# A change to a kernel

A Trainium2 kernel in raw Bass. Each change is traced through the code before it is run; then its result is given, and at the end why.

## The inputs

From the reference program:

~~~python
kernel_name = 'mk_xattn_ffn_d4_seqx_r8_6f2d93'
~~~

The reference program's inputs, by name, type and shape:

~~~text
x: float32 [1, 1024, 128]
ctx_1024: float32 [1, 6404, 128]
mask_BxSxS2_bf1: bool [1, 1024, 6404]
L0_xattn_Wq: float32 [128, 128]
L0_xattn_bq: float32 [128]
L0_xattn_Wk: float32 [128, 128]
L0_xattn_bk: float32 [128]
L0_xattn_Wv: float32 [128, 128]
L0_xattn_bv: float32 [128]
L0_xattn_Wo: float32 [128, 128]
L0_xattn_bo: float32 [128]
L0_ffn_w_gate: float32 [128, 8]
L0_ffn_c_fc: float32 [8, 128, 384]
L0_ffn_c_proj: float32 [8, 192, 128]
L1_xattn_W_q: float32 [128, 128]
L1_xattn_b_q: float32 [128]
L1_xattn_W_k: float32 [128, 128]
L1_xattn_b_k: float32 [128]
L1_xattn_W_v: float32 [128, 128]
L1_xattn_b_v: float32 [128]
L1_xattn_W_out: float32 [128, 128]
L1_xattn_b_out: float32 [128]
L1_ffn_norm_w: float32 [128]
L1_ffn_router_w: float32 [128, 8]
L1_ffn_w1: float32 [8, 128, 256]
L1_ffn_w3: float32 [8, 128, 256]
L1_ffn_w2: float32 [8, 256, 128]
L2_xattn_Wq: float32 [128, 128]
L2_xattn_Wk: float32 [128, 128]
L2_xattn_Wv: float32 [128, 128]
L2_xattn_Wo: float32 [128, 128]
L2_ffn_router_w: float32 [128, 8]
L2_ffn_router_b: float32 [8]
L2_ffn_expert_up: float32 [8, 512, 128]
L2_ffn_expert_down: float32 [8, 128, 512]
L3_xattn_W_q: float32 [128, 128]
L3_xattn_b_q: float32 [128]
L3_xattn_W_k: float32 [128, 128]
L3_xattn_b_k: float32 [128]
L3_xattn_W_v: float32 [128, 128]
L3_xattn_b_v: float32 [128]
L3_xattn_W_o: float32 [128, 128]
L3_xattn_b_o: float32 [128]
L3_ffn_Wr: float32 [8, 128]
L3_ffn_br: float32 [8]
L3_ffn_Wl1: float32 [8, 128, 512]
L3_ffn_bl1: float32 [8, 512]
L3_ffn_Wl2: float32 [8, 256, 128]
L3_ffn_bl2: float32 [8, 128]
L3_ffn_biases_N: float32 [8]
~~~

## The kernel

This version passes the check below. Parts that the changes do not touch are left out, as marked.

~~~python
from collections import namedtuple
from contextlib import ExitStack
import concourse.bass as bass
from concourse import mybir
ALU = mybir.AluOpType
ACT = mybir.ActivationFunctionType
AX = mybir.AxisListType
F32 = mybir.dt.float32
F16 = mybir.dt.float16
U32 = mybir.dt.uint32
U16 = mybir.dt.uint16
U8 = mybir.dt.uint8
I32 = mybir.dt.int32
P = 128
D = 128
T = 1024
NT = T // P
KEYS = 6404
HEADS, DH = 16, 8
HG = 4
NG = HEADS // HG
ROWS = P // HG
STACK = 3 * DH
QB = 512
QT = QB // P
KT = -(-KEYS // P)
CH = 512
NCH = -(-KEYS // CH)
VC = DH + 1
M_ROW = 3 * DH
M_SCALE = 64.0
SCALE = float(DH) ** -0.5
E = 8
CAPACITY = 512
MASKED = 32768.0
M_LEAST = -16384.0
FOLD = 4
FOLDS = 5
PIECES = QT * HG
RING = 4
CTX_RING = 3
W_RING = 3
H_RING = 4
HALVES = [[(qt, c, 2 * half + j) for qt in range(QT) for c in range(NCH) for j in range(2)] for half in range(2)]
ITEMS = HALVES[0] + HALVES[1]
MASK_N = KEYS * T // P // 2 // PIECES
assert MASK_N * 2 * PIECES * P == KEYS * T and 257 * MASK_N < 1 << 24
K_PIECES = [(0, 16), (16, 32), (32, 48), (48, KT)]
FFN = [dict(fs=96, nk=2, gated=True, loops=1, alpha=1.0, beta=0.0),
# ... lines 50 to 52 left out
def keys_of(kt):
    return min(P, KEYS - kt * P)
def chunk_of(c):
    return min(CH, KEYS - c * CH)
def chunk(c):
    return slice(c * CH, c * CH + chunk_of(c))
def tiles_of(c):
    return range(4 * c, min(4 * c + 4, KT))
def softmax(l):
    return l != 2
def unit(u):
    return u // 2, u % 2
def phase(p):
    return p // 8, p // NG % 2, p % NG
def by_dve(u, lp):
    return u in (3, 4, 7)
Step = namedtuple("Step", "eng what key")
SEM_OF = dict(score="score", av="av", max="mx", flipmax="mx", oT="mx", exp="exp", red="red", finc="red", norm="red")
GROUP = dict(PE="bgP", ACT="bgA", DVE="bgV", POOL="bgG")
DMAS = dict(kload=4, ctx=1, wexp=2, cwput=1, cwget=1, kput=3, wattn=5, wo=2, wffn=2, out=1)
SIDE = ("max", "flipmax", "oT", "oflip", "oproj", "xT", "logit", "count", "cwT", "up", "down", "yT", "kv", "qproj")
SIDE_RING = 3
def last_use(what, key):
    if what in ("max", "flipmax", "oT", "oflip", "oproj", "xT", "logit", "count", "cwT", "yT", "qproj"):
# ... lines 77 to 89 left out
def raises(s):
    l = s.key[0] // 2 if s.what.startswith("route") else 0
    if (s.eng, s.what) == ("POOL", "gateb"):
        return 2
    return {"routea": 4 if l == 3 else 3, "routeb": 6, "routec": 11 if l == 0 else 6, "routed": 3 if l == 0 else 1,
            "bqs": 2, "b1s": 2, "ksplit": 2}.get(s.what, 1)
# ... lines 96 to 121 left out
    def more(s):
        return {("wffn", 1): 1, ("wffn", 2): 1, ("wffn", 3): 3}.get((s.what, s.key[0]), 0) - (s.what == "wffn")
# ... lines 124 to 136 left out
    def of(self, eng):
        return [s for s in self.steps if s.eng == eng]
    def sem(self, what, *key):
        return self.where[what, key][:2] if (what, key) in self.where else (None, 0)
    def before(self, what, *key):
        name, n, k = self.where[what, key]
        return n - k
def kv_steps(l):
    out = []
    for c in range(NCH):
        out.append((1, Step("SP", "ctx", (l, c))))
        out.append((8, Step("PE", "kv", (l, c, 0))))
        out.append((0, Step("ACT", "kc", (l, c))))
        out.append((0, Step("POOL", "ksplit", (l, c))))
        out.append((8, Step("PE", "kv", (l, c, 1))))
        out.append((0, Step("ACT", "vc", (l, c))))
        out.append((2, Step("SP", "kput", (l, c))))
    return out
def norm_steps(u, tag):
    out = []
    if tag in ("f", "a"):
        out += [(2, Step("DVE", "sum", (u, tag))), (1, Step("DVE", "mean", (u, tag))), (1, Step("POOL", "center", (u, tag)))]
    out += [(1, Step("POOL", "square", (u, tag))), (7, Step("DVE", "sumsq", (u, tag))), (1, Step("DVE", "var", (u, tag))),
            (1, Step("ACT", "root", (u, tag))), (5, Step("DVE", "rstd", (u, tag))), (1, Step("POOL", "scale", (u, tag)))]
    if tag[0] == "r":
        out += [(1, Step("POOL", "weight", (u, tag)))]
    return out
def flip_steps(u, tag):
    return [(8, Step("PE", "xT", (u, tag))), (1, Step("ACT", "xTc", (u, tag)))]
def pass_steps(u, lp):
    l, b = unit(u)
    f = FFN[l]
    out = [(6, Step("PE", "logit", (u, lp))), (3, Step("DVE", "routea", (u, lp))), (2, Step("DVE", "routeb", (u, lp))),
           (3, Step("ACT", "rexp", (u, lp))), (6, Step("DVE", "routec", (u, lp)))]
    if l == 0:
        out.append((6, Step("PE", "count", (u, lp))))
    out += [(2, Step("DVE", "routed", (u, lp))), (4, Step("PE", "cwT", (u, lp))), (1, Step("ACT", "cwTc", (u, lp))),
            (2, Step("SP", "cwput", (u, lp)))]
    for k in range(W_RING):
        out.append((0, Step("SP", "wexp", (u, lp, k))))
    out.append((0, Step("SP", "cwget", (u, lp, 0))))
    if f["gated"] and l != 3:
# ... lines 179 to 181 left out
    def down(k, c):
        out.append((1, Step("PE", "down", (u, lp, k, c))))
        if c == n - 1:
            if by_dve(u, lp):
                out.append((3, Step("DVE", "ysum", (u, lp, k))))
            else:
                out.append((0, Step("ACT", "yc", (u, lp, k))))
                out.append((0, Step("POOL", "ysum", (u, lp, k))))
            if k + W_RING < E:
                out.append((0, Step("SP", "wexp", (u, lp, k + W_RING))))
# ... lines 192 to 254 left out
def placed(at, steps, taken):
    out = []
    for gap, s in steps:
        at += gap
        if s is not None and s.eng == "PE":
            at += (1 - at) % 4
            while at in taken:
                at += 4
            taken.add(at)
        if s is not None:
            out.append((at, s))
    return out
def loads(u):
    l, b = unit(u)
    out = []
    if b:
        if l + 2 < 4:
            out += [(2, Step("SP", "wattn", (l + 2,))), (0, Step("DVE", "bqs", (l + 2,)))]
        if l + 1 < 4:
            out.append((0, Step("SP", "wo", (l + 1,))))
        out.append((0, Step("SP", "wffn", (l,))))
        if l == 3:
            out.append((0, Step("DVE", "b1s", (l,))))
    return out
COST = dict(red=0.62, resid=0.7, sum=0.7, sumsq=0.7, yadd=0.7, norm=0.35, rden=0.3, finc=0.7, fina=0.3, finb=0.2, routea=1.6, routeb=1.2,
            routec=1.6, routed=0.4, gatea=0.7, gateb=0.7, ysum=0.7)
Q = 4 * KT
LEAD = 12
# ... lines 283 to 311 left out
    back.sort(key=lambda x: x[0])
    def window(p):
        return max(first * Q, (p - 1) * Q - LEAD), p * Q - LEAD
# ... lines 315 to 318 left out
    def find(half, t, most):
        nonlocal spent
        a, e = window(p)
        for _ in range(most):
            if done[half] < len(HALVES[0]) and (t >= e - 8 or spent < total * (t + 1 - a) / (e - 8 - a)):
                i = half * len(HALVES[0]) + done[half]
                out.append(Step("PE", "max", (p, i)))
                out.append(Step("DVE", "red", (p, i)))
                done[half] += 1
                spent += COST["red"]
# ... lines 329 to 362 left out
def plain(steps):
    return [s for gap, s in steps if s is not None]
def opening_steps():
    taken = set()
    both = placed(0, finish_steps(-2), taken) + placed(60, finish_steps(-1), taken) + placed(6, kv_steps(0), taken)
    both.sort(key=lambda x: x[0])
    out = [s for at, s in both]
    for p in range(2):
        out += [Step("SP", "kload", (p, i)) for i in range(len(K_PIECES))]
    out += [Step("POOL", "fill", (0,)), Step("POOL", "fill", (1,))]
    return out
class Chain:
    def __init__(self, engine, sem, n=0):
        self.engine, self.sem, self.n, self.first = engine, sem, n, n
    def after(self):
        if self.n > self.first:
            self.engine.wait_ge(self.sem, self.n)
        return self.engine
    def did(self, instruction):
        instruction.then_inc(self.sem, 1)
        self.n += 1
def build(nc, A, out):
    ctx = ExitStack()
    with ctx:
        def sb(name, shape, dt=F32):
            return ctx.enter_context(nc.sbuf_tensor(name, shape, dt))
        pe, act, dve, pool, sp = nc.tensor, nc.scalar, nc.vector, nc.gpsimd, nc.sync
        S = ctx.enter_context(nc.psum_tensor("scores", [P, 4, CH], F32))
        MX = ctx.enter_context(nc.psum_tensor("side", [P, 3, CH], F32))
        AV = ctx.enter_context(nc.psum_tensor("av", [P, CH], F32))
        Y = MX[:, 2, :]
        xs = sb("xs", [P, NT, D])
        xn = sb("xn", [P, QT, D])
        xnT = sb("xnT", [P, QB])
        sq = sb("sq", [P, QT, D])
        zs = sb("zs", [P, QT, D])
        stat = sb("stat", [P, 4, QT])
        K = [sb("KA", [P, KEYS], F16), sb("KB", [P, KEYS], F16)]
        V = [sb("VA", [P, KT, HEADS, VC]), sb("VB", [P, KT, HEADS, VC])]
        ctxc = sb("ctxc", [P, CTX_RING, CH])
        Qst = sb("Qst", [P, NG, T], F16)
        QP = [sb(f"QP{i}", [P, QB], F16) for i in range(3)]
        prob = sb("prob", [P, RING, 2 * QB])
        kb32 = sb("kb32", [P, 2, CH])
        hi16 = sb("hi16", [P, 2, CH], F16)
        lo16 = sb("lo16", [P, 2, CH], F16)
        mpart = sb("mpart", [P, QT, HG, NCH])
        mm = sb("mm", [P, QT, HG])
        Mx = sb("Mx", [P, QT, HG, ROWS])
        oS = sb("oS", [P, QB])
        o_tok = sb("o_tok", [P, QT, D])
        rden = sb("rden", [P, QT, HG])
        cst = sb("cst", [P, 3])
        ident = sb("ident", [P, P])
        upper = sb("upper", [P, P])
        ones = sb("ones", [P, P])
# ... lines 419 to 428 left out
        kst = nc.dram_tensor("kstacks", [2, NG, HG, STACK, KEYS], F16, kind="Internal").ap()
        cwd = nc.dram_tensor("weights", [E, QB], F32, kind="Internal").ap()
# ... lines 431 to 472 left out
        sem = {n: ctx.enter_context(nc.semaphore("s_" + n)) for n in names}
        cleared = range(min(h.num for h in sem.values()), max(h.num for h in sem.values()) + 1)
        assert len(cleared) == len(sem)
        d_const = ctx.enter_context(nc.semaphore("d_const"))
        consts = 0
        def rows(h):
            return slice(ROWS * h, ROWS * h + ROWS)
        def block(b):
            return slice(b * QB, b * QB + QB)
        def tiles(b):
            return slice(b * QT, b * QT + QT)
        def barrier():
            nc.all_engine_barrier(sems_to_clear=cleared)
        def broadcast(ap, shape):
            return ap.broadcast_to(shape)
        def waiter(engine):
            seen = {}
            def wait_ge(name, n):
                if n > seen.get(name, 0):
                    engine.wait_ge(sem[name], n)
                    seen[name] = n
            return wait_ge
        def state_of(u):
            l, b = unit(u)
            return zs[:] if l == 1 else xs[:, tiles(b), :]
        def last_pass(u):
            return FFN[unit(u)[0]]["loops"] - 1
        def pair_of(o, *key):
            i = 2 * (o.pair[key] % 2)
            return S[:, i:i + 2, :]
        def bank_of(o, what, *key):
            return MX[:, o.bank[what, key], :]
        def tensor(o):
            wait_ge = waiter(pe)
            def pair_free(*key):
                n = o.pair[key]
                if n >= 2:
                    wait_ge(*o.sem("exp", *o.pairs[n - 2]))
                return pair_of(o, *key)
            def bank_free(what, *key):
                if o.before_it[what, key]:
                    used, k = o.before_it[what, key]
                    wait_ge(*o.sem(used, *k))
                return bank_of(o, what, *key)
            for s in o.of("PE"):
# ... lines 518 to 585 left out
                elif s.what == "xT":
                    u, tag = s.key
                    bank = bank_free("xT", u, tag)
                    wait_ge(*o.sem("weight" if tag[0] == "r" else "scale", u, tag))
                    if u == -1:
                        wait_ge(*o.sem("xTc", -2, "a"))
# ... lines 592 to 668 left out
        def scalar(o):
            wait_ge = waiter(act)
            r = 0
            for s in o.of("ACT"):
                if s.what == "exp":
                    p, kt, half = s.key
                    l = phase(p)[0]
                    n = keys_of(kt)
                    e = 2 * (p * KT + kt) + half
                    wait_ge(*o.sem("score", p, kt, half))
                    if r >= RING:
                        wait_ge("av", (r - RING) // 2 + 1)
                    r += 1
                    pair = pair_of(o, p, kt, half)[0:n]
                    act.activation(prob[0:n, e % RING, :], pair.rearrange("p a b -> p (a b)"),
                                   ACT.Exp if softmax(l) else ACT.Sigmoid, scale=SCALE).then_inc(sem["exp"], 1)
                elif s.what == "drain":
                    p, = s.key
                    wait_ge(*o.sem("av", p, KT - 1))
                    wait_ge(*o.sem("oT", p - 1))
                    act.activation(oS[:], AV[:], ACT.Copy).then_inc(sem["bgA"], 1)
                elif s.what == "oflipc":
                    wait_ge(*o.sem("oflip", *s.key))
                    act.activation(xnT[:], bank_of(o, "oflip", *s.key), ACT.Copy).then_inc(sem["bgA"], 1)
                elif s.what == "root":
                    wait_ge(*o.sem("var", *s.key))
                    act.activation(stat[:, 2, :], stat[:, 1, :], ACT.Sqrt).then_inc(sem["bgA"], 1)
                elif s.what == "xTc":
                    wait_ge(*o.sem("xT", *s.key))
                    act.activation(xnT[:], bank_of(o, "xT", *s.key), ACT.Copy).then_inc(sem["bgA"], 1)
                elif s.what == "rexp":
                    wait_ge(*o.sem("routeb", *s.key))
                    act.activation(t2[:], t1[:], ACT.Exp).then_inc(sem["bgA"], 1)
                elif s.what == "cwTc":
                    u, lp = s.key
                    wait_ge(*o.sem("cwT", u, lp))
                    act.activation(cwT, bank_of(o, "cwT", u, lp)[0:E, :], ACT.Copy, scale=0.5 if FFN[unit(u)[0]]["gated"] else 1.0).then_inc(sem["bgA"], 1)
                elif s.what == "tanh":
                    u, lp, k, j = s.key
                    l = unit(u)[0]
                    fs, ch = FFN[l]["fs"], 2 * k + j
                    wait_ge(*o.sem("up", u, lp, k, j))
                    if l == 3:
                        wait_ge(*o.sem("b1s", 3))
                    if ch >= 2:
                        wait_ge(*o.sem("gatea" if by_dve(u, lp) else "gateb", u, lp, k - 1, j))
                    act.activation(tb[0:fs, ch % 2, :], bank_of(o, "up", u, lp, k, j)[0:fs, :], ACT.Tanh, scale=0.5,
                                   bias=b1h[:, k, j:j + 1] if l == 3 else 0.0).then_inc(sem["bgA"], 1)
                elif s.what == "ac":
                    u, lp, k, j = s.key
# ... lines 719 to 723 left out
                    act.activation(ag[0:fs, ch % 2, 0, :], bank_of(o, "up", u, lp, k, j)[0:fs, :], ACT.Identity if l == 3 else ACT.Copy,
                                   bias=b1[:, k, j:j + 1] if l == 3 else 0.0).then_inc(sem["bgA"], 1)
                elif s.what == "gc":
                    u, lp, k, j = s.key
# ... lines 728 to 732 left out
                    act.activation(ag[0:fs, ch % 2, 1, :], bank_of(o, "up", u, lp, k, nk + j)[0:fs, :], ACT.Identity if l == 3 else ACT.Copy,
                                   bias=b1[:, k, nk + j:nk + j + 1] if l == 3 else 0.0).then_inc(sem["bgA"], 1)
                elif s.what == "upc":
                    u, lp, k, j = s.key
                    wait_ge(*o.sem("up", u, lp, k, j))
                    wait_ge(*o.sem("gelu", u, lp, k - 1))
                    act.activation(ag[:, j // 2, j % 2, :], bank_of(o, "up", u, lp, k, j), ACT.Copy).then_inc(sem["bgA"], 1)
                elif s.what == "gelu":
                    u, lp, k = s.key
                    wait_ge(*o.sem("upc", u, lp, k, 3))
                    wait_ge(*o.sem("down", u, lp, k - 1, 3))
                    act.activation(hT[:], ag[:].rearrange("p a b c -> p (a b) c"), ACT.Gelu).then_inc(sem["bgA"], 1)
                elif s.what == "yc":
                    u, lp, k = s.key
                    wait_ge(*o.sem("down", u, lp, k, FFN[unit(u)[0]]["nk"] - 1))
                    wait_ge(*o.sem("ysum", u, lp, k - 2))
                    act.activation(yb[:, k % 2, :], bank_of(o, "down", u, lp, k), ACT.Copy).then_inc(sem["bgA"], 1)
                elif s.what == "qsplit":
                    u, g = s.key
# ... lines 752 to 755 left out
                    act.activation(q16[:, g, :], bank, ACT.Identity, bias=bq[l % 2][:, 1, g:g + 1], scale=gamma)
                    act.activation(q32[:, g, :], bank, ACT.Identity, bias=bq[l % 2][:, 0, g:g + 1], scale=beta).then_inc(sem["bgA"], 1)
                elif s.what == "kc":
                    l, c = s.key
# ... lines 760 to 763 left out
                    else:
                        wait_ge(*o.sem("ksplit", l - 1, NCH - 2 + c))
                    act.activation(kb32[:, c % 2, 0:w], bank_of(o, "kv", l, c, 0)[:, 0:w], ACT.Identity, bias=bk[l % 2][:]).then_inc(sem["bgA"], 1)
                elif s.what == "vc":
                    l, c = s.key
                    bank, kts = bank_of(o, "kv", l, c, 1), tiles_of(c)
                    wait_ge(*o.sem("kv", l, c, 1))
                    for part in ([t for t in kts if keys_of(t) == P], [t for t in kts if keys_of(t) < P]):
                        if part:
                            a, k, n = part[0], len(part), keys_of(part[0])
                            src = bank[0:n, (a % 4) * P:(a % 4 + k) * P].rearrange("p (k h c) -> p k h c", k=k, h=HEADS)
                            last = act.activation(V[l % 2][0:n, a:a + k, :, 0:DH], src, ACT.Copy)
                    last.then_inc(sem["bgA"], 1)
        def vector(o):
            wait_ge = waiter(dve)
            full = [P, QT, E]
            for s in o.of("DVE"):
# ... lines 781 to 786 left out
                elif s.what == "fina":
                    for half in range(2):
                        wait_ge(*o.sem("red", *s.key, (half + 1) * len(HALVES[0]) - 1))
                    dve.tensor_reduce(mm[:], mpart[:], AX.X, ALU.max).then_inc(sem["bgV"], 1)
                elif s.what == "finb":
                    wait_ge(*o.sem("fina", *s.key))
                    wait_ge(*o.sem("flipmax", s.key[0] - 1))
                    dve.tensor_scalar(Mx[:, :, :, M_ROW], mm[:], -1.0 / M_SCALE, None, ALU.mult).then_inc(sem["bgV"], 1)
                elif s.what == "finc":
                    p, = s.key
                    wait_ge(*o.sem("flipmax", p))
                    dve.tensor_tensor(QP[p % 3][:], QP[p % 3][:], bank_of(o, "flipmax", p), ALU.add).then_inc(sem["red"], 1)
                elif s.what == "rden":
                    p, = s.key
                    wait_ge(*o.sem("oT", p))
                    wait_ge(*o.sem("norm", p - 1))
                    o_heads = bank_of(o, "oT", p).rearrange("p (q h c) -> p q h c", q=QT, h=HG)
                    dve.reciprocal(rden[:], o_heads[:, :, :, DH]).then_inc(sem["bgV"], 1)
                elif s.what == "norm":
                    p, = s.key
# ... lines 807 to 814 left out
                    else:
                        dve.tensor_copy(dst, o_heads).then_inc(sem["red"], 1)
                elif s.what == "resid":
                    u, = s.key
                    x = xs[:, tiles(u % 2), :]
                    wait_ge(*o.sem("boadd", u))
                    wait_ge(*o.sem("oproj", u))
                    dve.tensor_tensor(x, x, bank_of(o, "oproj", u).rearrange("p (t d) -> p t d", d=D), ALU.add).then_inc(sem["bgV"], 1)
                elif s.what == "sum":
                    u, tag = s.key
                    l, b = unit(u)
                    if u >= 0:
                        if tag == "f":
                            wait_ge(*o.sem("resid", u))
                        elif l == 1:
                            wait_ge(*o.sem("zadd", u))
                        else:
                            wait_ge(*o.sem("yadd", u, last_pass(u)))
                    dve.tensor_reduce(stat[:, 0, :], xs[:, tiles(b), :], AX.X, ALU.add).then_inc(sem["bgV"], 1)
                elif s.what == "mean":
                    wait_ge(*o.sem("sum", *s.key))
                    if s.key[0] == -1:
                        wait_ge(*o.sem("scale", -2, "a"))
                    dve.tensor_scalar(stat[:, 3, :], stat[:, 0, :], 1.0 / D, None, ALU.mult).then_inc(sem["bgV"], 1)
                elif s.what == "sumsq":
                    wait_ge(*o.sem("square", *s.key))
                    dve.tensor_reduce(stat[:, 0, :], sq[:], AX.X, ALU.add).then_inc(sem["bgV"], 1)
                elif s.what == "var":
                    eps = 1e-6 if s.key[1][0] == "r" else 1e-5
                    wait_ge(*o.sem("sumsq", *s.key))
                    dve.tensor_scalar(stat[:, 1, :], stat[:, 0, :], 1.0 / D, eps, ALU.mult, ALU.add).then_inc(sem["bgV"], 1)
                elif s.what == "rstd":
                    wait_ge(*o.sem("root", *s.key))
                    dve.reciprocal(stat[:, 3, :], stat[:, 2, :]).then_inc(sem["bgV"], 1)
                elif s.what == "routea":
                    u, lp = s.key
                    l = unit(u)[0]
                    v = Chain(dve, sem["bgV"], o.before("routea", u, lp))
                    wait_ge(*o.sem("logit", u, lp))
                    L = bank_of(o, "logit", u, lp)[:, 0:QT * E].rearrange("p (t e) -> p t e", e=E)
                    by = lg
                    if l >= 2:
                        wait_ge(*o.sem("wffn", l))
                        v.did(dve.tensor_tensor(lg[:], L, broadcast(rbias[:, 0, :].unsqueeze(1), full), ALU.add))
                    else:
                        v.did(dve.tensor_copy(lg[:], L))
                    if l == 3:
                        v.did(v.after().tensor_tensor(sel[:], lg[:], broadcast(rbias[:, 1, :].unsqueeze(1), full), ALU.add))
                        by = sel
                    v.after()
                    for t in range(QT):
                        last = dve.max(top[:, t, :], by[:, t, :])
# ... lines 867 to 872 left out
                    v = Chain(dve, sem["bgV"], o.before("routeb", *s.key))
# ... lines 874 to 885 left out
                    v = Chain(dve, sem["bgV"], o.before("routec", u, lp))
# ... lines 887 to 901 left out
                elif s.what == "routed":
                    u, lp = s.key
                    l = unit(u)[0]
                    v = Chain(dve, sem["bgV"], o.before("routed", u, lp))
                    if l == 0:
                        wait_ge(*o.sem("count", u, lp))
                        L = bank_of(o, "count", u, lp)[:, 0:QT * E].rearrange("p (t e) -> p t e", e=E)
# ... lines 909 to 914 left out
                elif s.what == "gatea":
# ... lines 916 to 922 left out
                    dve.scalar_tensor_tensor(a, tb[0:fs, ch % 2, :], 1.0, a if l == 3 else bank_of(o, "up", u, lp, k, j)[0:fs, :],
                                             ALU.add, ALU.mult).then_inc(sem["bgV"], 1)
                elif s.what == "gateb":
                    u, lp, k, j = s.key
# ... lines 927 to 933 left out
                    if l == 3:
                        dve.scalar_tensor_tensor(hT[:, ch % H_RING, :], g, b1[:, k, nk + j:nk + j + 1], a, ALU.add, ALU.mult).then_inc(sem["bgV"], 1)
                    else:
                        dve.tensor_tensor(hT[0:fs, ch % H_RING, :], g, a, ALU.mult).then_inc(sem["bgV"], 1)
                elif s.what == "upc":
                    u, lp, k, j = s.key
                    wait_ge(*o.sem("up", u, lp, k, j))
                    wait_ge(*o.sem("gelu", u, lp, k - 1))
                    dve.tensor_copy(ag[:, j // 2, j % 2, :], bank_of(o, "up", u, lp, k, j)).then_inc(sem["bgV"], 1)
                elif s.what == "ysum":
                    u, lp, k = s.key
                    bank = bank_of(o, "down", u, lp, k)
                    wait_ge(*o.sem("down", u, lp, k, FFN[unit(u)[0]]["nk"] - 1))
                    if k == 0:
                        wait_ge(*o.sem("cwput", u, lp))
                        dve.tensor_copy(yT, bank).then_inc(sem["bgV"], 1)
                    else:
                        wait_ge(*o.sem("ysum", u, lp, k - 1))
                        dve.tensor_tensor(yT, yT, bank, ALU.add).then_inc(sem["bgV"], 1)
                elif s.what == "yadd":
                    u, lp = s.key
                    x = state_of(u)
                    wait_ge(*o.sem("yT", u, lp))
                    dve.tensor_tensor(x, x, bank_of(o, "yT", u, lp).rearrange("p (t d) -> p t d", d=D), ALU.add).then_inc(sem["bgV"], 1)
                elif s.what == "bqs":
                    l, = s.key
                    wait_ge(*o.sem("wattn", l))
                    for j, factor in enumerate((beta, gamma)):
                        dve.tensor_scalar(bq[l % 2][:, j, :], bqr[l % 2][:], factor, None, ALU.mult).then_inc(sem["bgV"], 1)
                elif s.what == "b1s":
                    wait_ge(*o.sem("wffn", 3))
                    dve.tensor_scalar(b1h[:], b1[:, :, 0:2], 0.5, None, ALU.mult).then_inc(sem["bgV"], 1)
                    dve.tensor_scalar(b2d[:], b2[:], 2.0, None, ALU.mult).then_inc(sem["bgV"], 1)
        def gpsimd(o):
            wait_ge = waiter(pool)
            full = [P, QT, D]
            for s in o.of("POOL"):
                if s.what == "fill":
# ... lines 972 to 974 left out
                    wait_ge(*o.sem("qadd", p // NG - 2, g))
                    pool.tensor_copy(QP[p % 3][:], Qst[:, g, block(b)]).then_inc(sem["bgG"], 1)
                elif s.what == "bvadd":
                    u, = s.key
                    l = unit(u)[0]
                    wait_ge(*o.sem("norm", NG * u + NG - 1))
                    wait_ge(*o.sem("wo", l))
                    pool.tensor_tensor(o_tok[:], o_tok[:], broadcast(bvo[l % 2][:, 0, :].unsqueeze(1), full), ALU.add).then_inc(sem["bgG"], 1)
                elif s.what == "boadd":
                    u, = s.key
                    l, b = unit(u)
                    x = xs[:, tiles(b), :]
                    wait_ge(*o.sem("wo", l))
                    pool.tensor_tensor(x, x, broadcast(bvo[l % 2][:, 1, :].unsqueeze(1), full), ALU.add).then_inc(sem["bgG"], 1)
                elif s.what == "center":
                    u, tag = s.key
                    wait_ge(*o.sem("mean", u, tag))
                    if u == -1:
                        wait_ge(*o.sem("xT", -2, "a"))
                    pool.tensor_tensor(xn[:], xs[:, tiles(u % 2), :], broadcast(stat[:, 3, :].unsqueeze(2), full), ALU.subtract).then_inc(sem["bgG"], 1)
                elif s.what == "square":
                    u, tag = s.key
                    x = zs if tag[0] == "r" else xn
                    if tag == "r0":
                        wait_ge(*o.sem("zcopy", u))
                    elif tag == "r1":
                        wait_ge(*o.sem("yadd", u, 0))
                    else:
                        wait_ge(*o.sem("center", u, tag))
                    pool.tensor_tensor(sq[:], x[:], x[:], ALU.mult).then_inc(sem["bgG"], 1)
                elif s.what == "scale":
                    u, tag = s.key
                    x = zs if tag[0] == "r" else xn
                    wait_ge(*o.sem("rstd", u, tag))
                    pool.tensor_tensor(xn[:], x[:], broadcast(stat[:, 3, :].unsqueeze(2), full), ALU.mult).then_inc(sem["bgG"], 1)
                elif s.what == "weight":
                    u, tag = s.key
                    wait_ge(*o.sem("wffn", 1))
                    wait_ge(*o.sem("scale", u, tag))
                    pool.tensor_tensor(xn[:], xn[:], broadcast(normw[:].unsqueeze(1), full), ALU.mult).then_inc(sem["bgG"], 1)
                elif s.what == "zcopy":
                    wait_ge(*o.sem("scale", *s.key, "f"))
                    pool.tensor_copy(zs[:], xn[:]).then_inc(sem["bgG"], 1)
                elif s.what == "zadd":
                    u, = s.key
                    x = xs[:, tiles(u % 2), :]
                    wait_ge(*o.sem("yadd", u, last_pass(u)))
                    pool.tensor_tensor(x, x, zs[:], ALU.add).then_inc(sem["bgG"], 1)
                elif s.what == "xk":
                    u, lp, k = s.key
                    wait_ge(*o.sem("xTc", u, f"r{lp}" if unit(u)[0] == 1 else "f"))
                    wait_ge(*o.sem("cwget", u, lp, k))
                    if k >= 2:
                        wait_ge(*o.sem("up", u, lp, k - 2, 3))
                    pool.tensor_tensor(xk[:, k % 2, :], xnT[:], cwb[:, k % 2, :], ALU.mult).then_inc(sem["bgG"], 1)
                elif s.what == "gatea":
                    u, lp, k, j = s.key
# ... lines 1032 to 1034 left out
                    wait_ge(*o.sem("gc", u, lp, k, j))
                    pool.tensor_tensor(a, a, g, ALU.mult).then_inc(sem["bgG"], 1)
                elif s.what == "gateb":
                    u, lp, k, j = s.key
                    fs, ch = FFN[unit(u)[0]]["fs"], 2 * k + j
                    t = tb[0:fs, ch % 2, :]
                    wait_ge(*o.sem("tanh", u, lp, k, j))
                    pool.tensor_scalar(t, t, 1.0, None, ALU.add).then_inc(sem["bgG"], 1)
                    if ch >= H_RING:
                        wait_ge(*o.sem("down", u, lp, k - 2, j))
                    pool.wait_ge(sem["bgG"], o.before("gateb", u, lp, k, j) + 1)
                    pool.tensor_tensor(hT[0:fs, ch % H_RING, :], t, ag[0:fs, ch % 2, 0, :], ALU.mult).then_inc(sem["bgG"], 1)
                elif s.what == "gatec":
                    u, lp, k, j = s.key
                    h = hT[:, (2 * k + j) % H_RING, :]
                    wait_ge(*o.sem("gateb", u, lp, k, j))
                    wait_ge(*o.sem("cwget", u, lp, k))
                    pool.tensor_tensor(h, h, cwb[:, k % 2, :], ALU.mult).then_inc(sem["bgG"], 1)
                elif s.what == "hscale":
                    u, lp, k, j = s.key
                    h = hT[:, 2 * j:2 * j + 2, :]
                    wait_ge(*o.sem("gelu", u, lp, k))
                    wait_ge(*o.sem("cwget", u, lp, k))
                    pool.tensor_tensor(h, h, broadcast(cwb[:, k % 2, :].unsqueeze(1), [P, 2, QB]), ALU.mult).then_inc(sem["bgG"], 1)
                elif s.what == "ysum":
                    u, lp, k = s.key
                    wait_ge(*o.sem("yc", u, lp, k))
                    if k == 0:
                        wait_ge(*o.sem("cwput", u, lp))
                        pool.tensor_copy(yT, yb[:, 0, :]).then_inc(sem["bgG"], 1)
                    else:
                        wait_ge(*o.sem("ysum", u, lp, k - 1))
                        pool.tensor_tensor(yT, yT, yb[:, k % 2, :], ALU.add).then_inc(sem["bgG"], 1)
                elif s.what == "qadd":
                    u, g = s.key
                    wait_ge(*o.sem("qsplit", u, g))
                    pool.tensor_tensor(Qst[:, g, block(u % 2)], q32[:, g, :], q16[:, g, :], ALU.add).then_inc(sem["bgG"], 1)
                elif s.what == "ksplit":
                    l, c = s.key
# ... lines 1074 to 1076 left out
                    wait_ge(*(o.sem("kput", l, c - 2) if c >= 2 else o.sem("kput", l - 1, NCH - 2 + c)))
                    pool.tensor_copy(hi16[:, slot, 0:w], k).then_inc(sem["bgG"], 1)
                    pool.wait_ge(sem["bgG"], o.before("ksplit", l, c) + 1)
                    pool.tensor_tensor(lo16[:, slot, 0:w], k, hi16[:, slot, 0:w], ALU.subtract).then_inc(sem["bgG"], 1)
        def wattn(l, done):
            for dst, src in ((Wq, "Wq"), (Wk, "Wk"), (Wv, "Wv"), (bqr, "bq"), (bk, "bk")):
                sp.dma_start(dst[l % 2][:], A[f"{src}{l}"]).then_inc(done, 16)
        def wo(l, done):
            sp.dma_start(Wo[l % 2][:], A[f"Wo{l}"]).then_inc(done, 16)
            sp.dma_start(bvo[l % 2][:], A[f"bvo{l}"].partition_broadcast(P)).then_inc(done, 16)
# ... lines 1087 to 1167 left out
        def run(steps):
            o = Order(steps)
            sync(o)
            tensor(o)
            scalar(o)
            vector(o)
            gpsimd(o)
            barrier()
        FIRST = [(qt, h) for qt in range(QT) for h in range(HG)]
        def first_sync():
            flat = A["mask"].rearrange("(p r) k -> p (r k)", p=P)
            for i in range(PIECES):
                if i >= 2:
                    sp.wait_ge(sem["msum"], i - 1)
                sp.dma_start(mstage[:, i % 2, 0:MASK_N].bitcast(U8), flat[:, 2 * i * MASK_N:2 * (i + 1) * MASK_N]).then_inc(sem[f"mload{i % 2}"], 16)
            sp.wait_ge(sem["msum"], PIECES)
        def first_tensor():
            n_pair = n_max = 0
            def max_product(qt, c, h):
                nonlocal n_max
                if n_max >= 2:
                    pe.wait_ge(sem["red"], n_max - 1)
                pe.matmul(MX[:, n_max % 2, 0:chunk_of(c)], QP[0][rows(h), qt * P:(qt + 1) * P], K[0][rows(h), chunk(c)],
                          start=True, stop=True).then_inc(sem["mx"], 1)
                n_max += 1
# ... lines 1193 to 1209 left out
        def maxima_flip(reads, steps):
            pe.wait_ge(sem["red"], reads)
            pe.wait_ge(sem["dvs"], steps)
            for qt in range(QT):
                last = pe.transpose(MX[:, 0, qt * P:(qt + 1) * P], Mx[:, qt, :, :].rearrange("p h r -> p (h r)"), ident[:])
            last.then_inc(sem["mtr"], 1)
# ... lines 1216 to 1230 left out
            def max_read(qt, c, h):
                nonlocal n_max
                dve.wait_ge(sem["mx"], n_max + 1)
                dve.tensor_reduce(mpart[:, qt, h, c:c + 1], MX[:, n_max % 2, 0:chunk_of(c)], AX.X, ALU.max).then_inc(sem["red"], 1)
                n_max += 1
# ... lines 1236 to 1273 left out
        def maxima_vector(reads, masked):
            dve.wait_ge(sem["red"], reads)
            dve.tensor_reduce(mm[:], mpart[:], AX.X, ALU.max).then_inc(sem["dvs"], 1)
            n = 1
            if masked:
                dve.wait_ge(sem["dvs"], n)
                dve.tensor_scalar(mm[:], mm[:], M_LEAST * M_SCALE, None, ALU.max).then_inc(sem["dvs"], 1)
                n += 1
            dve.wait_ge(sem["dvs"], n)
            dve.tensor_scalar(Mx[:, :, :, M_ROW], mm[:], -1.0 / M_SCALE, None, ALU.mult).then_inc(sem["dvs"], 1)
            dve.wait_ge(sem["mtr"], 1)
            dve.tensor_tensor(QP[0][:], QP[0][:], MX[:, 0, :], ALU.add).then_inc(sem["red"], 1)
        def any_sync():
            for t in range(NT):
                if t:
                    sp.wait_ge(sem["msum"], t)
                sp.dma_start(row_u8, A["mask"][t * P:(t + 1) * P, :]).then_inc(sem["mload0"], 16)
        def any_vector():
            dve.tensor_scalar(bigI[:], ident[:], MASKED, None, ALU.mult).then_inc(sem["vec"], 1)
            for t in range(NT):
                dve.wait_ge(sem["mload0"], 16 * (t + 1))
                dve.tensor_reduce(rowany[:, t:t + 1], row_u8, AX.X, ALU.max).then_inc(sem["msum"], 1)
            dve.wait_ge(sem["msum"], NT)
            dve.tensor_scalar(rowany[:], rowany[:], -1.0, 1.0, ALU.mult, ALU.add).then_inc(sem["vec"], 1)
        MASK_TILES = [(qt, c) for qt in range(QT) for c in range(NCH)]
        MASK_ITEMS = [(qt, c, h) for qt, c in MASK_TILES for h in range(HG)]
        def masked_load_sync(g):
            for h in range(HG):
                sp.dma_start(K[0][ROWS * h:ROWS * h + STACK, :], kst[0, g, h]).then_inc(sem["row"], 16)
            sp.wait_ge(sem["row"], 16 * HG)
        def masked_fill(b, g):
            pool.tensor_copy(QP[0][:], Qst[:, g, block(b)]).then_inc(sem["vec"], 1)
        def masked_max_sync(b):
            for j, (qt, c) in enumerate(MASK_TILES):
                if j >= 2:
                    sp.wait_ge(sem["mconv1"], j - 1)
                first = b * QB + qt * P
                sp.dma_start(m8[:, 1, j % 2, 0:chunk_of(c)], A["mask"][first:first + P, chunk(c)]).then_inc(sem[f"mload{2 + j % 2}"], 16)
        def masked_max_pool():
            for j, (qt, c) in enumerate(MASK_TILES):
                w = chunk_of(c)
                pool.wait_ge(sem[f"mload{2 + j % 2}"], 16 * (j // 2 + 1))
                if j >= 2:
                    pool.wait_ge(sem["mx"], HG * (j - 1))
                pool.tensor_scalar(m16[:, 1, j % 2, 0:w], m8[:, 1, j % 2, 0:w], 1.0, MASKED, ALU.subtract, ALU.mult).then_inc(sem["mconv1"], 1)
        def masked_max_tensor():
            for i, (qt, c, h) in enumerate(MASK_ITEMS):
                j, w = i // HG, chunk_of(c)
                bank = MX[:, i % 2, 0:w]
                if h == 0:
                    pe.wait_ge(sem["mconv1"], j + 1)
                if i >= 2:
                    pe.wait_ge(sem["red"], i - 1)
                pe.matmul(bank, QP[0][rows(h), qt * P:(qt + 1) * P], K[0][rows(h), chunk(c)], start=True, stop=False)
                pe.matmul(bank, bigI[:], m16[:, 1, j % 2, 0:w], start=False, stop=True).then_inc(sem["mx"], 1)
            maxima_flip(len(MASK_ITEMS), 3)
        def masked_max_vector():
            for i, (qt, c, h) in enumerate(MASK_ITEMS):
                dve.wait_ge(sem["mx"], i + 1)
                dve.tensor_reduce(mpart[:, qt, h, c:c + 1], MX[:, i % 2, 0:chunk_of(c)], AX.X, ALU.max).then_inc(sem["red"], 1)
            maxima_vector(len(MASK_ITEMS), True)
        def masked_sync(b):
            for kt in range(KT):
                n = keys_of(kt)
                if kt >= 2:
                    sp.wait_ge(sem["mconv0"], kt - 1)
                sp.dma_start(m8[0:n, 0, kt % 2, :], A["maskT"][kt * P:kt * P + n, block(b)]).then_inc(sem[f"mload{kt % 2}"], 16)
        def masked_pool():
            for kt in range(KT):
                n = keys_of(kt)
                pool.wait_ge(sem[f"mload{kt % 2}"], 16 * (kt // 2 + 1))
                if kt >= 2:
                    pool.wait_ge(sem["score"], 2 * (kt - 1))
                pool.tensor_scalar(m16[0:n, 0, kt % 2, :], m8[0:n, 0, kt % 2, :], 1.0, MASKED, ALU.subtract, ALU.mult).then_inc(sem["mconv0"], 1)
        def masked_tensor(g):
            def attend(kt):
                n = keys_of(kt)
                pe.wait_ge(sem["exp"], 2 * kt + 2)
                for h in range(HG):
                    last = pe.matmul(AV[ROWS * h:ROWS * h + VC, :], V[0][0:n, kt, g * HG + h, :],
                                     prob[0:n, (2 * kt + h // 2) % RING, (h % 2) * QB:(h % 2) * QB + QB], start=kt == 0, stop=kt == KT - 1)
                last.then_inc(sem["av"], 1)
# ... lines 1356 to 1369 left out
            attend(KT - 1)
            pe.wait_ge(sem["bgA"], 1)
            for qt in range(QT):
                last = pe.transpose(MX[:, 0, qt * P:(qt + 1) * P], oS[:, qt * P:(qt + 1) * P], ident[:])
            last.then_inc(sem["mx"], 1)
        def masked_scalar():
            for r in range(2 * KT):
                n = keys_of(r // 2)
                act.wait_ge(sem["score"], r + 1)
                if r >= RING:
                    act.wait_ge(sem["av"], (r - RING) // 2 + 1)
                act.activation(prob[0:n, r % RING, :], S[0:n, 2 * (r % 2):2 * (r % 2) + 2, :].rearrange("p a b -> p (a b)"),
                               ACT.Exp, scale=SCALE).then_inc(sem["exp"], 1)
            act.wait_ge(sem["av"], KT)
            act.activation(oS[:], AV[:], ACT.Copy).then_inc(sem["bgA"], 1)
        def masked_vector(g):
            o = MX[:, 0, :].rearrange("p (q h c) -> p q h c", q=QT, h=HG)
            dst = o_tok[:, :, g * ROWS:(g + 1) * ROWS].rearrange("p q (h c) -> p q h c", h=HG)
            dve.wait_ge(sem["mx"], 1)
            dve.tensor_scalar(rden[:], o[:, :, :, DH], 1e-30, None, ALU.max).then_inc(sem["vec"], 1)
            dve.wait_ge(sem["vec"], 1)
            dve.reciprocal(rden[:], rden[:]).then_inc(sem["vec"], 1)
            dve.wait_ge(sem["vec"], 2)
            dve.tensor_tensor(dst, o[:, :, :, 0:DH], broadcast(rden[:].unsqueeze(3), [P, QT, HG, DH]), ALU.mult).then_inc(sem["vec"], 1)
        def rest_tensor():
            for kt in range(KT):
                n = keys_of(kt)
                last = pe.matmul(Y[:, 0:HEADS * VC], ones[0:n, :], V[0][0:n, kt, :, :].rearrange("p h c -> p (h c)"),
                                 start=kt == 0, stop=kt == KT - 1)
            last.then_inc(sem["rest"], 1)
        def rest_vector(b):
            v = Chain(dve, sem["vec"])
            mean = Y[:, 0:HEADS * VC].rearrange("p (h c) -> p h c", h=HEADS)[:, :, 0:DH]
            dve.wait_ge(sem["rest"], 1)
            v.did(dve.tensor_scalar(vmean[:].rearrange("p (h c) -> p h c", h=HEADS), mean, 1.0 / KEYS, None, ALU.mult))
            for t in range(QT):
                none = rowany[:, b * QT + t:b * QT + t + 1]
                v.did(v.after().scalar_tensor_tensor(o_tok[:, t, :], vmean[:], none, o_tok[:, t, :], ALU.mult, ALU.add))
# ... lines 1408 to 1427 left out
            rest_vector(b)
            barrier()
        def setup():
            nonlocal consts
            for dst, src in ((xs, A["x"].rearrange("(t p) d -> p t d", p=P)), (cst, A["cst"]), (ident, A["ident"]),
                             (upper, A["upper"]), (ones, A["ones"])):
                sp.dma_start(dst[:], src).then_inc(d_const, 16)
                consts += 16
            sp.dma_start(iota[:], A["iota"].partition_broadcast(P)).then_inc(d_const, 16)
            consts += 16
            for l in range(2):
                wattn(l, d_const)
                consts += 5 * 16
            wo(0, d_const)
            consts += 2 * 16
            pool.memset(V[0][:, :, :, DH:VC], 1.0)
            pool.memset(V[1][:, :, :, DH:VC], 1.0)
            pool.memset(zeros[:], 0.0)
            dve.memset(Mx[:], 0.0).then_inc(sem["vec"], 1)
            for k in K:
                dve.memset(k[:].bitcast(F32), 0.0).then_inc(sem["vec"], 1)
            for eng in (pe, act, dve, pool, sp):
                eng.wait_ge(d_const, consts)
            dve.wait_ge(sem["vec"], 3)
            for k in K:
                dve.tensor_scalar(k[:], k[:], rowc, None, ALU.add)
            for l in range(2):
                for j, factor in enumerate((beta, gamma)):
                    dve.tensor_scalar(bq[l][:, j, :], bqr[l][:], factor, None, ALU.mult)
            barrier()
        setup()
        run(opening_steps())
        first_sync()
        first_tensor()
        first_scalar()
        first_vector()
        barrier()
# ... lines 1465 to 1488 left out
    def stack(w):
        s = np.zeros((D, NG, HG, 4, DH), f)
        s[:, :, :, 0:3, :] = w.reshape(D, NG, HG, 1, DH)
        return s.reshape(D, NG, P)
# ... lines 1493 to 1526 left out
def kernel(**inputs):
# ... lines 1528 to 1532 left out
    for name, a in _layout(inputs).items():
        arrays[f"in_{name}"] = a
        args[name] = nc.dram_tensor(f"in_{name}", a.shape, _mybir.dt.from_np(a.dtype), kind="ExternalInput").ap()
    out = nc.dram_tensor("out_x", (T, D), _mybir.dt.from_np(arrays["in_x"].dtype), kind="ExternalOutput").ap()
# ... lines 1537 to 1540 left out
~~~

## The check

Each version is built for the chip and then run in the instruction-level simulator with its race detector on. The run must end, and the outputs must be finite and agree with the reference within bounds. A version can fail by a data race, a semaphore race, a deadlock, NaN or inf, wrong values, a read of memory that it has not written, or a refusal by the build. The simulator fills memory that was never written with NaN and refuses most reads of bytes that still belong to an earlier tile. The race detector takes semaphore waits and drains, with what follows from them, as order. Queue order serves between TensorE's matmuls and transposes, except in the row-tile case below; on another engine it does not order a compute instruction's write after an earlier compute instruction's read, whatever the distance. It also counts as data races, when nothing orders them, two engines on one PSUM bank and 32-partition quadrant, reads included; two matmuls from different row tiles of one tiling mode into one bank and quadrant; and two Pool instructions in which different Q7 cores both read or both write the same 16 partitions, the cores being counted from each operand's start partition. A wait on an engine's compute instruction covers its earlier compute instructions. Most reads of SBUF or PSUM bytes last written under another tensor's name are refused, padding included.

## Change 1, to the kernel above

~~~diff
--- before.py
+++ after.py
@@ -156,8 +156,8 @@
     out = []
     if tag in ("f", "a"):
         out += [(2, Step("DVE", "sum", (u, tag))), (1, Step("DVE", "mean", (u, tag))), (1, Step("POOL", "center", (u, tag)))]
-    out += [(1, Step("POOL", "square", (u, tag))), (7, Step("DVE", "sumsq", (u, tag))), (1, Step("DVE", "var", (u, tag))),
-            (1, Step("ACT", "root", (u, tag))), (5, Step("DVE", "rstd", (u, tag))), (1, Step("POOL", "scale", (u, tag)))]
+    out += [(1, Step("POOL", "square", (u, tag))), (7, Step("DVE", "sumsq", (u, tag))), (1, Step("POOL", "var", (u, tag))),
+            (0, Step("POOL", "rstd", (u, tag))), (0, Step("POOL", "scale", (u, tag)))]
     if tag[0] == "r":
         out += [(1, Step("POOL", "weight", (u, tag)))]
     return out
@@ -397,6 +397,7 @@
         sq = sb("sq", [P, QT, D])
         zs = sb("zs", [P, QT, D])
         stat = sb("stat", [P, 4, QT])
+        minus_half = sb("minus_half", [P, QT])
         K = [sb("KA", [P, KEYS], F16), sb("KB", [P, KEYS], F16)]
         V = [sb("VA", [P, KT, HEADS, VC]), sb("VB", [P, KT, HEADS, VC])]
         ctxc = sb("ctxc", [P, CTX_RING, CH])
@@ -690,9 +691,6 @@
                 elif s.what == "oflipc":
                     wait_ge(*o.sem("oflip", *s.key))
                     act.activation(xnT[:], bank_of(o, "oflip", *s.key), ACT.Copy).then_inc(sem["bgA"], 1)
-                elif s.what == "root":
-                    wait_ge(*o.sem("var", *s.key))
-                    act.activation(stat[:, 2, :], stat[:, 1, :], ACT.Sqrt).then_inc(sem["bgA"], 1)
                 elif s.what == "xTc":
                     wait_ge(*o.sem("xT", *s.key))
                     act.activation(xnT[:], bank_of(o, "xT", *s.key), ACT.Copy).then_inc(sem["bgA"], 1)
@@ -830,6 +828,8 @@
                             wait_ge(*o.sem("zadd", u))
                         else:
                             wait_ge(*o.sem("yadd", u, last_pass(u)))
+                    else:
+                        wait_ge(*o.sem("var", -2, "a"))
                     dve.tensor_reduce(stat[:, 0, :], xs[:, tiles(b), :], AX.X, ALU.add).then_inc(sem["bgV"], 1)
                 elif s.what == "mean":
                     wait_ge(*o.sem("sum", *s.key))
@@ -839,13 +839,6 @@
                 elif s.what == "sumsq":
                     wait_ge(*o.sem("square", *s.key))
                     dve.tensor_reduce(stat[:, 0, :], sq[:], AX.X, ALU.add).then_inc(sem["bgV"], 1)
-                elif s.what == "var":
-                    eps = 1e-6 if s.key[1][0] == "r" else 1e-5
-                    wait_ge(*o.sem("sumsq", *s.key))
-                    dve.tensor_scalar(stat[:, 1, :], stat[:, 0, :], 1.0 / D, eps, ALU.mult, ALU.add).then_inc(sem["bgV"], 1)
-                elif s.what == "rstd":
-                    wait_ge(*o.sem("root", *s.key))
-                    dve.reciprocal(stat[:, 3, :], stat[:, 2, :]).then_inc(sem["bgV"], 1)
                 elif s.what == "routea":
                     u, lp = s.key
                     l = unit(u)[0]
@@ -1002,6 +995,13 @@
                     else:
                         wait_ge(*o.sem("center", u, tag))
                     pool.tensor_tensor(sq[:], x[:], x[:], ALU.mult).then_inc(sem["bgG"], 1)
+                elif s.what == "var":
+                    eps = 1e-6 if s.key[1][0] == "r" else 1e-5
+                    wait_ge(*o.sem("sumsq", *s.key))
+                    pool.tensor_scalar(stat[:, 1, :], stat[:, 0, :], 1.0 / D, eps, ALU.mult, ALU.add).then_inc(sem["bgG"], 1)
+                elif s.what == "rstd":
+                    wait_ge(*o.sem("var", *s.key))
+                    pool.tensor_tensor(stat[:, 3, :], stat[:, 1, :], minus_half[:], ALU.pow).then_inc(sem["bgG"], 1)
                 elif s.what == "scale":
                     u, tag = s.key
                     x = zs if tag[0] == "r" else xn
@@ -1443,6 +1443,7 @@
             pool.memset(V[0][:, :, :, DH:VC], 1.0)
             pool.memset(V[1][:, :, :, DH:VC], 1.0)
             pool.memset(zeros[:], 0.0)
+            pool.memset(minus_half[:], -0.5)
             dve.memset(Mx[:], 0.0).then_inc(sem["vec"], 1)
             for k in K:
                 dve.memset(k[:].bitcast(F32), 0.0).then_inc(sem["vec"], 1)
~~~

### Trace

1. The hunks in order.
   - `norm_steps`: `var` moves from DVE to POOL, `root` on ACT disappears, `rstd` moves from DVE to POOL, and the gaps shrink.
   - `build`: adds `minus_half`, [P, QT] F32, 16 bytes per partition.
   - `scalar`: drops the `root` branch, which read stat[:, 1, :] and wrote stat[:, 2, :].
   - `vector`, `sum`: adds an `else` to `if u >= 0:` holding `wait_ge(*o.sem("var", -2, "a"))`.
   - `vector`: drops the `var` and `rstd` branches.
   - `gpsimd`: gains `var` (reads stat 0, writes stat 1) and `rstd` (reads stat 1 and `minus_half`, writes stat 3), both raising `bgG`.
   - `setup`: adds `pool.memset(minus_half[:], -0.5)`.

2. `norm_steps`. Tag "a" with unit u gives, in order: DVE sum, DVE mean, POOL center, POOL square, DVE sumsq, POOL var, POOL rstd, POOL scale. Offsets are sum 2, mean 3, center 4, square 5, sumsq 12, and 13 for var, rstd and scale. Could the zero gaps reorder the last three? `both.sort(key=lambda x: x[0])` sorts on the time alone and Python's sort is stable, so their order survives. `raises` yields 1 for each by default, matching the single `then_inc` in each new branch. Neither name is in `SEM_OF`, so `GROUP` assigns POOL's `bgG`, which is the semaphore incremented.

3. `minus_half`. It is written in `setup` by a Pool memset over all [P, QT], with `barrier()` between it and `run(opening_steps())`. The first read is `rstd` inside that run, under the same name. The bytes are therefore written and ordered. The growth of 16 bytes is small, and a total cannot be formed from the printed lines.

4. Operand legality. `pool.tensor_tensor(stat[:, 3, :], stat[:, 1, :], minus_half[:], ALU.pow)` has three [P, 4] F32 SBUF operands starting at partition 0. No operand is in PSUM, which the Trainium skill forbids to GpSimd on its PSUM page. The skill does not say whether `pow` is accepted there, so a refusal stays possible but unsupported. Numerically, var + eps to the power -0.5 is the reciprocal square root that Sqrt and reciprocal gave.

5. The removed ACT `root` and its waits. `root` waited `var`, and `rstd` waited `root`. The data chain is now sumsq (DVE) → var (waits `sumsq`) → rstd (waits `var`) → scale (waits `rstd`). Each Pool-to-Pool dependence has its own wait. stat[:, 2, :] no longer has a reader or writer in the printed lines.

6. Does `rstd` overwrite stat[:, 3, :] while `center` still reads it? `square` waits `center`, `sumsq` waits `square`, `var` waits `sumsq`, and `rstd` waits `var`. The read is finished. For unit -1, `var` writes stat 1 after `rstd` of -2 read it: center(-1) waits mean(-1), which waits `o.sem("scale", -2, "a")`, and that scale waited rstd(-2). Ordered as well.

7. The new hazard on stat[:, 0, :]. `var` now reads it on Pool while a later `sum` writes it on DVE. For u = -1 the added wait on var(-2) is exactly the needed edge. For tag "a" with u >= 0, `sum` waits `yadd` or `zadd`, downstream of the same unit's earlier scale. For tag "f" it waits `resid`, which waits `oproj` on PE; the schedule placing it relative to the previous unit's `xT` is left out, so that edge is not fully visible.

8. Which units reach the added `else`? The text reads `if u >= 0:` ... `else: wait_ge(*o.sem("var", -2, "a"))`, and the `else` is indented with the outer `if`, not with `if tag == "f"`. It is taken for every negative u. `opening_steps` places `finish_steps(-2)` and `finish_steps(-1)`, so both -2 and -1 are candidates. `finish_steps` is left out, but printed lines identify its norm: mean for -1 waits `("scale", -2, "a")`, center for -1 waits `("xT", -2, "a")`, and the PE branch waits `("xTc", -2, "a")`. Unit -2 thus has a norm under tag "a", and `norm_steps` puts `sum` into every "a" norm.

9. First trip by hand, u = -2. DVE issues `sum(-2, "a")`. u >= 0 is false, so it takes the `else` and looks up `o.sem("var", -2, "a")`. Is the lookup perhaps empty because var has not been emitted? `run` does `o = Order(steps)` before `vector(o)`, and `sem` returns `self.where[what, key][:2]` whenever the step is in the list; `where` therefore describes the whole run, not the steps emitted so far. Both units' steps are in one list.

10. The value waited for. On Pool, unit -2 contributes center, square and var, each raising `bgG` by one. So the count for var(-2) is at least 3. `waiter` starts with an empty `seen` in each run, so 3 > 0 and the instruction `wait_ge(bgG, >= 3)` really is emitted before the `tensor_reduce`.

11. Can `bgG` reach that count while DVE stands there? var(-2) waits `sumsq(-2)`, a DVE step behind the blocked one. Independently, center(-2) waits `mean(-2)`, and mean waits `sum(-2)`. Pool stops at center at the latest, before square and var. The count attached to var includes center and square, which come after that stop. The cycle is sum(-2) → var(-2) → sumsq(-2) → square(-2) → center(-2) → mean(-2) → sum(-2). No engine outside it can increment `bgG`.

12. The middle and last cases. For u = -1 alone the wait would be satisfiable, since var(-2) precedes it at offset 13 against 62. For u from 0 to 7 the `else` is not entered. Only the very first norm is caught, but it lies in the first `run`, before any attention.

13. Weighing. Certain on every schedule is the self-wait: the first `sum` waits for a `var` that is computed from its own result. The possible concerns, `pow` on Pool and the partly unseen "f" edge, are weaker; only a build refusal would come earlier, and nothing printed supports one. The forecast is that the opening run stops with DVE waiting on `bgG`, Pool on `bgV`, and PE behind Pool's scale.

Verdict before the run: it deadlocks (chance of passing: 3 in 100).

### Result

The version deadlocked.

~~~text
DeadlockException: Deadlock detected!
simulate(): machine quiescent with 68 timeline(s) still parked — deadlock:
  core 0 I-100: parked on SemWait { wait: SyncWait { sync_type: semaphore, id: 108, ant_name: Some("s_bgG"), wait_mode: sem_ge_imm, wait_value: Some(7), wait_reg: None }, receive_overhead_ns: 0 }
  core 0 I-221: parked on SemWait { wait: SyncWait { sync_type: semaphore, id: 108, ant_name: Some("s_bgG"), wait_mode: sem_ge_imm, wait_value: Some(5), wait_reg: None }, receive_overhead_ns: 29 }
  core 0 I-347: parked on SemWait { wait: SyncWait { sync_type: semaphore, id: 105, ant_name: Some("s_bgP"), wait_mode: sem_ge_imm, wait_value: Some(2), wait_reg: None }, receive_overhead_ns: 8 }
[cut]
~~~

## Trying a fix

Steps 9 to 11 found this self-wait. By their schedule, the wait for 5 on `s_bgG` fits `xT(-2)` behind `scale`, 7 likely `kput` behind `ksplit`, and 2 on `s_bgP` fits `xTc(-2)`. DVE's wait for 3 is likely cut. Only unit -1 needs the edge.

~~~diff
--- before.py
+++ after.py
@@ -829,5 +829,5 @@
                         else:
                             wait_ge(*o.sem("yadd", u, last_pass(u)))
-                    else:
+                    elif u == -1:
                         wait_ge(*o.sem("var", -2, "a"))
                     dve.tensor_reduce(stat[:, 0, :], xs[:, tiles(b), :], AX.X, ALU.add).then_inc(sem["bgV"], 1)
~~~

The first `sum` now issues without waiting on its own result, while `sum(-1)` still waits until Pool has read stat[:, 0, :] in `var(-2)`. No semaphore count or allocation changes. The deadlock may have hidden an inaccuracy of `pow` on Pool, or a race at tag "f", whose order against the previous unit's `var` likely comes through `xT` and `oproj` on PE. Both look less likely than a pass. Chance of passing: 84 in 100.

The patched version passed the check.

The run confirms that the opening run ends and that `pow` on Pool builds and agrees within bounds; the patched version was not run on a chip. The patch cures the fault and gives up no part of the change: `sum(-1)` was already behind `rstd(-2)` in DVE's queue. Which step holds each printed wait, and the "f" path through PE, are guesses resting on left-out lines. No other printed place needs the mend.

## Why change 1 failed

The rule is in the code: a wait whose increment depends on the waiting step never ends. `Order(steps)` knows the whole run, so a lookup of a later step gives a real count, not an empty wait.

Before the change DVE computed `var(-2)` itself, and its `rstd(-2)` waited through `root` on that read before `sum(-1)` could overwrite stat 0.

A chip would hang too: the Trainium skill's page on debugging hangs names unsatisfiable semaphore waits as a cause.

The trace in hindsight. The forecast was right. Steps 8 to 11 decided it and hold: the `else` belongs to the outer `if`, the lookup gives a real wait, and the chain returns to the first `sum`. By the printed gaps, var(-2) is `bgG` 3, within step 10's "at least 3".

Steps 2, 8 and 12 rested partly on the left-out `finish_steps`; the deadlock and the passing repair fit their reading.

Two doubts are settled for the build and simulator: the patched version keeps `ALU.pow` on Pool and the "f" edge of step 7, and it passed. Neither was shown on a chip.

To carry over. When a reader moves to another engine and a wait is added to guard the overwrite of its input, check that the guard's branch excludes every unit in which the awaited step depends on the waiting step, here the first.
